# A change to a kernel

A Trainium2 kernel in raw Bass. Each change is traced through the code before it is run; then its result is given, and at the end why.

## The kernel

This version passes the check below. Parts that the changes do not touch are left out, as marked.

~~~python
import math
from collections import namedtuple
from contextlib import ExitStack, contextmanager
import numpy as np
import concourse.bass as bass
from concourse import mybir
P = 128
RING = 16
HALF = RING // 2
# ... lines 10 to 15 stand in the diff
FP32 = mybir.dt.float32
INT32 = mybir.dt.int32
ALU = mybir.AluOpType
ACT = mybir.ActivationFunctionType
AXX = mybir.AxisListType.X
ENGINES = mybir.ALL_ENGINES
def sizes(nodes, edges):
    tiles = math.ceil(edges / P / RING) * RING
    blocks = 2 * math.ceil((nodes + P) / P / 2)
# ... lines 25 to 28 left out
def phase(nc, *names):
    sems = {n: nc.alloc_semaphore(name=f"{n}_{nc.next_id()}") for n in names}
    with nc.Block() as block:
        yield block, namedtuple("Semaphores", list(sems))(**sems)
    nc.clear_and_free_semaphores(list(sems.values()))
    nc.all_engine_barrier(sem_only=True)
# ... lines 35 to 41 left out
def tiles_of(stack, nc):
    def sbuf(name, shape, dtype=FP32):
        return stack.enter_context(nc.sbuf_tensor(f"{name}_{nc.next_id()}", shape, dtype))
    def psum(name, shape=(P, 512), dtype=FP32):
        return stack.enter_context(nc.psum_tensor(f"{name}_{nc.next_id()}", list(shape), dtype))
    return sbuf, psum
def aggregate(nc, g, table, features, weights, heads, first_pass, softmax=False):
# ... lines 49 to 52 left out
    batches = RING // BATCH
    loops = g.tiles // RING
    with ExitStack() as stack:
        sbuf, psum = tiles_of(stack, nc)
        rows = sbuf("rows", [P, RING, table.shape[1]])
# ... lines 58 to 63 left out
        onehots = sbuf("onehots", [P, ONEHOTS, P])
        index = sbuf("index", [P, RING], INT32)
        sums = [[psum(f"sums{h}{c}") for c in range(chunks)] for h in range(2)]
        z_sums = [psum(f"z_sums{h}") for h in range(2)] if softmax else []
        gathered_names = [f"gathered{k}" for k in range(RING)]
        with phase(nc, "index_ready", "issued", "landed", "scaled", "onehot_ready", "summed", "added", "own",
# ... lines 70 to 132 left out
            def _(dve):
# ... lines 134 to 176 left out
                def add(h, base, summed, before):
# ... lines 178 to 183 left out
                    if softmax:
                        last = nc.vector.tensor_tensor(g.z[:, window], g.z[:, window], z_sums[h][0:heads, 0:P],
# ... lines 186 to 196 left out
                with dve.Fori(0, loops) as i:
# ... lines 198 to 200 left out
                    bases = list(bases)
                    for batch in range(batches):
# ... lines 203 to 208 left out
                        if batch == 0:
                            add(1, bases[0], i * batches + batches, i * 2 + 1)
                        if batch == 2:
                            add(0, bases[1], i * batches + (batches + HALF // BATCH), i * 2 + 2)
# ... lines 213 to 218 stand in the diff
        parts = 2 * HALF // COPIES
        zeros = sbuf("zeros", [P, (g.blocks + 1) * g.features // parts])
        x_window = sbuf("x_window", [P, 2, g.features])
        source_row = sbuf("source_row", [P, 2, HALF, P], INT32)
        values = sbuf("values", [P, 2, HALF, 3])
        onehots = sbuf("onehots", [P, BUFS, P])
# ... lines 225 to 228 left out
        index = sbuf("index", [P, 2, HALF], INT32)
        cross = sbuf("cross", [P, BUFS, P])
        rows = sbuf("rows", [P, HALF, g.features])
# ... lines 232 to 235 left out
        with phase(nc, "zeroed", "x_loaded0", "x_loaded1", "row_loaded0", "row_loaded1", "own", "index_ready",
# ... lines 237 to 336 left out
            def _(dve):
# ... lines 338 to 364 left out
                with dve.Fori(0, g.tiles // RING) as i:
                    for h in range(2):
                        base = dve.value_load(g.half_base[0:1, bass.ds(i * 2 + (h + 1), 1)], min_val=0,
                                              max_val=(g.blocks - 1) * P)
                        for k in range(HALF):
# ... lines 370 to 373 left out
                            nc.vector.tensor_scalar(same_source[:, b, :], source_row[:, h, k, :],
                                                    g.source_float[:, tile],
                                                    g.edge_values[:, tile, 0:1].rearrange("p a v -> p (a v)"),
                                                    ALU.is_equal, ALU.mult).then_inc(s.matrices, 1)
                        index_half(i, 1 - h, h)
                        window = bass.ds(base, P)
                        dve.wait_ge(s.crossed, i * RING + (BUFS + HALF * (h + 1)))
# ... lines 381 to 392 stand in the diff
                def _(dve):
                    nc.vector.tensor_scalar(offset[:], offset[:], float(P), None, ALU.subtract)
                    nc.vector.tensor_scalar(base_float[:], base_float[:], float(P),
                                            float((g.blocks - 1) * P), ALU.add, ALU.min).then_inc(s.moved, 1)
# ... lines 397 to 411 stand in the diff
        count[0] += 1
        instruction.then_inc(sem, 1)
        engine.wait_ge(sem, count[0])
    link.count = count
    return link
def inverse_root(nc, link, value, root, scratch):
    link(nc.vector.reciprocal(root[:], root[:]))
    link(nc.vector.tensor_tensor(scratch[:], root[:], root[:], ALU.mult))
# ... lines 420 to 425 stand in the diff
        iota_int = sbuf("iota_int", [P, P], INT32)
        lane_int = sbuf("lane_int", [P, 1], INT32)
# ... lines 428 to 433 left out
        chunk_before = sbuf("chunk_before", [P, g.tiles], INT32)
        attribute = sbuf("attribute", [P, g.tiles])
        weight = sbuf("weight", [P, g.tiles])
# ... lines 437 to 443 stand in the diff
        hid = t.L3_gnn_mw2.shape[0]
        with phase(nc, "loaded", "x_loaded", "iota", "own", "relu", "added", "gated", "kept",
                   "turned", "wide", "stored") as (block, s):
            @block.sync
            def _(sync):
                for out, dram in ((g.source[:, 0:g.tiles], t.src_tile),
# ... lines 450 to 455 left out
                    sync.dma_start(out, dram).then_inc(s.loaded, 16)
# ... lines 457 to 469 left out
            def _(pool):
                nc.gpsimd.iota(iota_int[:], [[1, P]], base=0, channel_multiplier=0).then_inc(s.iota, 1)
                nc.gpsimd.iota(lane_int[:], [[0, 1]], base=0, channel_multiplier=1).then_inc(s.iota, 1)
# ... lines 473 to 494 left out
            def _(dve):
# ... lines 496 to 524 left out
                nc.vector.tensor_reduce(small[:, 2:3], g.reset[:], AXX, ALU.min).then_inc(s.kept, 1)
                dve.wait_ge(s.turned, 1)
                nc.vector.tensor_copy(g.keep_row[:], turned[0:8, P:2 * P])
# ... lines 528 to 533 stand in the diff
                    if k == 0:
                        nc.vector.tensor_scalar(gate[:], hidden[:, 0, :], mlp[:, 2 * hid:2 * hid + 1], None,
                                                ALU.mult).then_inc(s.added, 1)
                    else:
                        dve.wait_ge(s.added, k)
                        nc.vector.scalar_tensor_tensor(
                            gate[:], hidden[:, k % 2, :], mlp[:, 2 * hid + k:2 * hid + k + 1], gate[:],
                            ALU.mult, ALU.add).then_inc(s.added, 1)
def degrees(nc, g, histogram):
    with ExitStack() as stack:
        sbuf, psum = tiles_of(stack, nc)
# ... lines 545 to 549 left out
        values = psum("values")[:, 0:3 * g.blocks].rearrange("p (b v) -> p b v", v=3)
        ends = psum("ends")[:, 0:3 * g.blocks].rearrange("p (b v) -> p b v", v=3)
# ... lines 552 to 562 left out
            def _(act):
                act.wait_ge(s.degree, 1)
                nc.scalar.activation(g.root_degree[:], degree[:], ACT.Sqrt).then_inc(s.rooted, 1)
# ... lines 566 to 589 left out
    first, op0, op1 = (g.reset, ALU.add, ALU.max) if largest else (g.keep, ALU.mult, ALU.add)
    row_first = g.reset_row if largest else g.keep_row
    with ExitStack() as stack:
        sbuf, psum = tiles_of(stack, nc)
        ends = sbuf("ends", [P, columns])
        row = sbuf("row", [columns, P + 1])
        carry = sbuf("carry", [P, columns])
        turned = psum("turned")
# ... lines 598 to 623 left out
        sbuf, _ = tiles_of(stack, nc)
        rows = sbuf("rows", [P, RING, heads])
        index = sbuf("index", [P, RING], INT32)
# ... lines 627 to 654 left out
def store_edges(nc, g, pairs):
    with phase(nc, "stored") as (block, s):
        @block.sync
        def _(sync):
            for dram, tile in pairs:
                sync.dma_start(dram, tile, allow_slow_non_contiguous=True).then_inc(s.stored, 16)
            sync.wait_ge(s.stored, 16 * len(pairs))
# ... lines 662 to 664 left out
        def _(pool):
            for b in range(g.blocks):
                nc.gpsimd.indirect_dma_start(
                    out[:, b, :], None, edges,
                    bass.IndirectOffsetOnAxis(ap=g.last_edge[:, b:b + 1], axis=0)).then_inc(s.gathered, 16)
            pool.wait_ge(s.gathered, 16 * g.blocks)
# ... lines 671 to 685 left out
        sbuf, psum = tiles_of(stack, nc)
# ... lines 687 to 691 left out
        turned = psum("turned")
# ... lines 693 to 730 left out
            def _(dve):
                nc.vector.memset(g.z, 1.0)
# ... lines 733 to 737 left out
            spread = sbuf("spread", [P, g.tiles, heads])
# ... lines 739 to 753 left out
                def _(act):
                    act.wait_ge(s.exponents, 1)
                    own = g.alpha_self[:, :, 0:heads]
                    nc.scalar.activation(own, own, ACT.Exp)
            to_edges(nc, g, a_dst, heads, scratch[heads], spread, filled)
            lay_out_weights(nc, g, filled, None, spread, heads, planes)
        aggregate_windows(nc, g, table, features, g.alpha, heads, softmax=True)
        normalisers(nc, g, heads)
def normalisers(nc, g, heads):
    banks, per_bank = 4, 4
    with ExitStack() as stack:
        _, psum = tiles_of(stack, nc)
        turned = [psum(f"turned{n}") for n in range(banks)]
# ... lines 767 to 789 left out
        sbuf, psum = tiles_of(stack, nc)
# ... lines 791 to 793 left out
        spread = whole[:, 0:size].rearrange("p (i v) -> p i v", v=both)
# ... lines 795 to 824 left out
            def _(dve):
                link = linker(dve, s.own)
                link(nc.vector.tensor_tensor(logit[:], logit[:], pair[:, :, 0:heads], ALU.add))
                link(nc.vector.scalar_tensor_tensor(logit[:], logit[:], 0.2, logit[:], ALU.mult, ALU.max))
                nc.vector.tensor_tensor(logit[:], logit[:], pair[:, :, heads:both], ALU.subtract
                                        ).then_inc(s.logits, 1)
            @block.scalar
            def _(act):
                nc.scalar.activation(node_self[:], node_self[:], ACT.Exp)
                act.wait_ge(s.logits, 1)
                nc.scalar.activation(logit[:], logit[:], ACT.Exp).then_inc(s.exponents, 1)
# ... lines 836 to 840 left out
            def _(dve):
                link = linker(dve, s.own)
                link(nc.vector.tensor_tensor(node[:], node[:], mask, ALU.mult))
                link(nc.vector.tensor_tensor(node[:], node[:], node_self[:], ALU.add))
                link(nc.vector.reciprocal(node_one[:], node[:]))
                link(nc.vector.tensor_tensor(g.alpha_self[:, :, 0:heads], node_self[:], node_one[:], ALU.mult))
# ... lines 847 to 849 left out
    rows = max(r for r in range(1, P + 1) if g.tiles % r == 0)
    groups = g.tiles // rows
    spare = spare[:].rearrange("p i v -> p (i v)")
    product = spare[:, 0:heads * g.tiles].rearrange("p (h i) -> p h i", h=heads)
    with ExitStack() as stack:
        sbuf, psum = tiles_of(stack, nc)
        by_tile = sbuf("by_tile", [rows, heads, groups, P])
        turned = [psum(f"turned{n}") for n in range(BUFS)]
# ... lines 858 to 869 left out
            def _(pe):
                pe.wait_ge(s.loaded, 16 * heads)
                for n, (h, k) in enumerate(jobs):
                    if n >= BUFS:
                        pe.wait_ge(s.copied, n - BUFS + 1)
                    nc.tensor.matmul(turned[n % BUFS][:, 0:rows], by_tile[:, h, k, :],
                                     g.identity[0:rows, 0:rows], start=True, stop=True).then_inc(s.turned, 1)
# ... lines 877 to 896 left out
    own_rows = spec.own is not None and not both
    turn = spec.own is not None and spec.finish != "last"
# ... lines 899 to 903 left out
    def nodes(i, j, count=1):
# ... lines 905 to 908 left out
        sbuf, psum = tiles_of(stack, nc)
# ... lines 910 to 927 left out
        turned = [psum(f"turned{n}") for n in range(depth)]
        product = [psum(f"product{n}") for n in range(2)]
# ... lines 930 to 1191 left out
    def nodes(i, j, count=1):
# ... lines 1193 to 1196 left out
        sbuf, psum = tiles_of(stack, nc)
# ... lines 1198 to 1201 left out
        mean = sbuf("mean", [P, g.blocks])
        variance = sbuf("variance", [P, g.blocks])
        spread = sbuf("spread", [P, g.blocks])
        root = sbuf("root", [P, g.blocks])
        turned = [psum(f"turned{n}") for n in range(depth)]
        product = [psum(f"product{n}") for n in range(2)]
# ... lines 1208 to 1323 left out
def load(nc, *pairs):
    with phase(nc, "loaded") as (block, s):
        @block.sync
        def _(sync):
            for tile, dram in pairs:
                sync.dma_start(tile, dram, allow_slow_non_contiguous=True).then_inc(s.loaded, 16)
            sync.wait_ge(s.loaded, 16 * len(pairs))
def by_rows(weight):
    return weight.rearrange("(c p) n -> p c n", p=min(P, weight.shape[0]))
def on_all(bias):
    return bias.unsqueeze(0).to_broadcast([P, bias.shape[0]])
def attention_factor(nc, factor, weight, att_src, att_dst, stack):
    heads, share = att_src.shape
    n = heads * share
    sbuf, _ = tiles_of(stack, nc)
    with ExitStack() as inner:
        sbuf, _ = tiles_of(inner, nc)
# ... lines 1341 to 1344 left out
            def _(sync):
                sync.dma_start(factor[:, :, 0:n], by_rows(weight)).then_inc(s.loaded, 16)
                for k, a in enumerate((att_src, att_dst)):
                    sync.dma_start(att[:, k, :], a.rearrange("h c -> (h c)").unsqueeze(0).to_broadcast([P, n])
                                   ).then_inc(s.loaded, 16)
# ... lines 1350 to 1359 left out
def build_program(nc, t, output):
    nodes, features, edges = t.nodes, t.x.shape[1], t.edges
    tiles, blocks = sizes(nodes, edges)
    g = Graph()
    g.nodes, g.features, g.tiles, g.blocks = nodes, features, tiles, blocks
    padded, slots = blocks * P, tiles * P
    heads, hidden = t.L1_gnn_att_src1.shape
    def dram(name, shape):
        return nc.dram_tensor(name, shape, FP32, kind="Internal").ap()
    g.half_offset_dram = dram("half_offset_dram", [P, tiles])
    g.half_base_float_dram = dram("half_base_float_dram", [1, tiles // HALF])
    g.source_flat, g.x_dram = t.src_flat, t.x
    support = [dram(f"support{n}", [padded + P, features]) for n in range(COPIES)]
    spare = dram("spare", [HALF, 2, P, P])
# ... lines 1374 to 1380 stand in the diff
    planes = dram("planes", [heads, slots])
    with ExitStack() as stack:
        sbuf, _ = tiles_of(stack, nc)
        g.source = sbuf("source", [P, tiles + RING], INT32)
        g.source_chunk = sbuf("source_chunk", [P, tiles + RING], INT32)
        g.edge_values = sbuf("edge_values", [P, tiles, 3])
        g.half_base = sbuf("half_base", [1, tiles // HALF + 1], INT32)
        g.half_base_float = sbuf("half_base_float", [1, tiles // HALF])
        g.half_last_window = sbuf("half_last_window", [1, 1], INT32)
        g.half_offset = sbuf("half_offset", [P, tiles])
# ... lines 1391 to 1393 left out
        g.keep = sbuf("keep", [P, tiles])
# ... lines 1395 to 1397 left out
        g.iota = sbuf("iota", [P, P])
        g.identity = sbuf("identity", [P, P])
        g.x = sbuf("x", [P, blocks, features])
        g.stats = sbuf("stats", [P, blocks, 6])
        g.weight_sum = sbuf("weight_sum", [P, blocks])
        g.root_degree = sbuf("root_degree", [P, blocks])
# ... lines 1404 to 1409 left out
        edge_weight = g.edge_values[:, :, 0:1].rearrange("p i a -> p a i")
        gate = g.edge_values[:, :, 1:2].rearrange("p i a -> p a i")
        def scoped():
            inner = ExitStack()
            return inner, tiles_of(inner, nc)[0]
        def spec(**fields):
            base = dict(features=features, own=None, heads=0, factor=None, feature_bias=None, rectify=False,
                        columns=features, bias=None, store=None, stored_columns=features)
            base.update(fields)
            return namedtuple("Spec", list(base))(**base)
        set_up(nc, g, t)
        zero_scratch(nc, g, scratch)
        inner, part = scoped()
# ... lines 1423 to 1431 stand in the diff
            load(nc, (top[:], by_rows(t.L0_gnn_W[0:features, :])), (bottom[:], by_rows(t.L0_gnn_W[features:, :])),
                 (bias[:], on_all(t.L0_gnn_b)))
            combine(nc, g, spec(own="x", support=support, factor=[top, bottom], bias=bias, finish="relu"))
# ... lines 1435 to 1440 left out
            def _(dve):
                nc.vector.memset(g.alpha[:, :, tiles:tiles + BATCH], 0.0)
        inner, part = scoped()
# ... lines 1444 to 1450 left out
        inner, part = scoped()
# ... lines 1452 to 1461 left out
        inner, part = scoped()
        with inner:
# ... lines 1464 to 1466 left out
            factor = part("factor", [hidden, 1, features])
            feature_bias, bias = part("feature_bias", [hidden, 1]), part("bias", [P, features])
            load(nc, (factor[:], by_rows(t.L1_gnn_Wf)), (feature_bias[:], t.L1_gnn_b2.unsqueeze(1)),
                 (bias[:], on_all(t.L1_gnn_bf)))
            combine(nc, g, spec(own=rows2, features=hidden, heads=1, factor=[factor], feature_bias=feature_bias,
                                bias=bias, finish="add"))
# ... lines 1473 to 1504 stand in the diff
        most = max(scratch)
        zeros = sbuf("zeros", [P, g.tiles * most])
        with phase(nc, "zeroed", "stored") as (block, s):
            @block.vector
            def _(dve):
                nc.vector.memset(zeros[:], 0.0).then_inc(s.zeroed, 1)
            @block.sync
            def _(sync):
                sync.wait_ge(s.zeroed, 1)
                for n, dram in scratch.items():
                    sync.dma_start(dram.rearrange("(p i) v -> p (i v)", p=P), zeros[:, 0:g.tiles * n]
                                   ).then_inc(s.stored, 16)
                sync.wait_ge(s.stored, 16 * len(scratch))
# ... lines 1518 to 1522 left out
    nodes, edges = inputs["x"].shape[0], inputs["src"].shape[0]
    tiles, blocks = sizes(nodes, edges)
# ... lines 1525 to 1532 left out
    before = np.concatenate([np.full(1, -1, dst.dtype), dst[:-1]])
# ... lines 1534 to 1538 left out
                  weight_tile=by_tile(pad(inputs["edge_weight"], 0)),
# ... lines 1540 to 1548 left out
    t.update(nodes=inputs["x"].shape[0], edges=inputs["src"].shape[0])
    output = nc.dram_tensor("out", inputs["x"].shape, FP32, kind="ExternalOutput").ap()
# ... lines 1551 to 1553 left out
~~~

## The check

Each version is built for the chip and then run in the instruction-level simulator with its race detector on. The run must end, and the outputs must be finite and agree with the reference within bounds. A version can fail by a data race, a semaphore race, a deadlock, NaN or inf, wrong values, a read of memory that it has not written, or a refusal by the build. The simulator fills memory that was never written with NaN and refuses most reads of bytes that still belong to an earlier tile.

## Change 1, to the kernel above

~~~diff
--- before.py
+++ after.py
@@ -10,6 +10,8 @@
 BUFS = 4
 BATCH = 4
 ONEHOTS = 8
+AHEAD = 16
+WITHIN = 2
 COPIES = 4
 BIG = 1e30
 WIDEST = 60.0
@@ -213,6 +215,410 @@
                 final = dve.value_load(g.half_base[0:1, g.tiles // HALF:g.tiles // HALF + 1], min_val=0,
                                        max_val=(g.blocks - 1) * P)
                 add(1, final, (g.tiles + RING) // BATCH, 2 * loops + 1)
+class Normalised:
+    names = ("stats_ready", "mean_ready", "variance_ready", "rooted", "inverted", "squared", "corrected",
+             "root_ready", "normal_ready")
+    def __init__(self, nc, g, sbuf):
+        self.nc, self.g = nc, g
+        self.stats, self.mean = sbuf("stats", [P, 6]), sbuf("mean", [P, 2])
+        self.spread, self.root = sbuf("spread", [P, 1]), sbuf("root", [P, 1])
+        self.inverse, self.square = sbuf("inverse", [P, 1]), sbuf("square", [P, 1])
+        self.normal = sbuf("normal", [P, g.features])
+    def act(self, act, s, b):
+        act.wait_ge(s.variance_ready, b + 1)
+        self.nc.scalar.activation(self.root[:], self.spread[:], ACT.Sqrt).then_inc(s.rooted, 1)
+    def dve(self, dve, s, b):
+        vector, x = self.nc.vector, x_of(self.g, b)
+        vector.bn_stats(self.stats[:], x).then_inc(s.stats_ready, 1)
+        dve.wait_ge(s.stats_ready, b + 1)
+        dve.sem_inc(s.issued, 1)
+        vector.bn_aggr(self.mean[:], self.stats[:]).then_inc(s.mean_ready, 1)
+        dve.wait_ge(s.mean_ready, b + 1)
+        vector.tensor_scalar(self.spread[:], self.mean[:, 1:2], 1e-5, None, ALU.add).then_inc(s.variance_ready, 1)
+        dve.wait_ge(s.rooted, b + 1)
+        vector.reciprocal(self.inverse[:], self.root[:]).then_inc(s.inverted, 1)
+        dve.wait_ge(s.inverted, b + 1)
+        vector.scalar_tensor_tensor(self.square[:], self.inverse[:], self.spread[:], self.inverse[:],
+                                    ALU.mult, ALU.mult).then_inc(s.squared, 1)
+        dve.wait_ge(s.squared, b + 1)
+        vector.tensor_scalar(self.square[:], self.square[:], -0.5, 1.5, ALU.mult, ALU.add).then_inc(s.corrected, 1)
+        dve.wait_ge(s.corrected, b + 1)
+        vector.tensor_tensor(self.inverse[:], self.inverse[:], self.square[:], ALU.mult).then_inc(s.root_ready, 1)
+        dve.wait_ge(s.root_ready, b + 1)
+        vector.tensor_scalar(self.normal[:], x, self.mean[:, 0:1], self.inverse[:], ALU.subtract, ALU.mult
+                             ).then_inc(s.normal_ready, 1)
+def nodes_of(b, count=P):
+    return bass.ds(b * P, count)
+def block_of(b):
+    return bass.ds(b, 1)
+def x_of(g, b):
+    return g.x[:, block_of(b), :].rearrange("p a f -> p (a f)")
+def by_chunk(bank):
+    return bank[:, 0:2 * P].rearrange("p (c n) -> p c n", c=2)
+def copy_sums(block, act, s, b, runs, zeros):
+    act.wait_ge(s.added, runs)
+    act.wait_ge(s.multiplied, b + 1)
+    act.sem_inc(s.landed, 1)
+    here = block.g.acc[:, :, nodes_of(b)]
+    block.nc.scalar.copy(block.sums[:], here).then_inc(s.sums_ready, 1)
+    act.wait_ge(s.sums_ready, b + 1)
+    act.sem_inc(s.landed, 1)
+    block.nc.scalar.copy(here, zeros).then_inc(s.cleared, 1)
+class ScaledBlock:
+    names = ("loaded", "own_loaded", "turned", "left_ready", "multiplied", "used", "finished", "stored")
+    def __init__(self, nc, g, sbuf, psum, own, factor, bias, store):
+        self.nc, self.g, self.own, self.store = nc, g, own, store
+        self.factor_dram, self.bias_dram = factor, bias
+        self.factor, self.bias = sbuf("factor", [P, 2, g.features]), sbuf("bias", [P, g.features])
+        self.own_rows, self.left = sbuf("own_rows", [P, g.features]), sbuf("left", [P, 2, P])
+        self.biased, self.out = sbuf("biased", [P, g.features]), sbuf("out", [P, g.features])
+        self.turned, self.product = psum("turned"), psum("product")
+    def sync_start(self, sync, s):
+        sync.dma_start(self.own_rows[:], self.own[0:P, :]).then_inc(s.own_loaded, 16)
+        sync.dma_start(self.factor[:], by_rows(self.factor_dram)).then_inc(s.loaded, 16)
+        sync.dma_start(self.bias[:], on_all(self.bias_dram)).then_inc(s.loaded, 16)
+        sync.sem_inc(s.stored, 16)
+    def sync(self, sync, s, b, final=False):
+        if not final:
+            sync.wait_ge(s.turned, b + 2)
+            sync.dma_start(self.own_rows[:], self.own[nodes_of(b + 1), :]).then_inc(s.own_loaded, 16)
+        sync.wait_ge(s.finished, b + 2)
+        sync.dma_start(self.store[nodes_of(b), :], self.out[:]).then_inc(s.stored, 16)
+    def sync_end(self, sync, s):
+        sync.wait_ge(s.stored, 16 * (self.g.blocks + 1))
+    def pe_start(self, pe, s):
+        pe.sem_inc(s.turned, 1)
+        pe.sem_inc(s.multiplied, 1)
+        pe.wait_ge(s.loaded, 32)
+    def pe_first(self, pe, s, b, runs):
+        matmul, identity = self.nc.tensor.matmul, self.g.identity[:]
+        pe.wait_ge(s.own_loaded, b * 16 + 16)
+        pe.wait_ge(s.added, runs)
+        pe.wait_ge(s.left_ready, b + 1)
+        for c in range(2):
+            to = by_chunk(self.turned)[:, c, :]
+            matmul(to, self.own_rows[:, c * P:(c + 1) * P], identity, start=c == 0, stop=False)
+            done = matmul(to, identity, self.g.acc[:, c, nodes_of(b)], start=False, stop=c == 1)
+        done.then_inc(s.turned, 1)
+    def pe_second(self, pe, s, b):
+        pe.wait_ge(s.left_ready, b + 2)
+        pe.wait_ge(s.used, b + 1)
+        for c in range(2):
+            done = self.nc.tensor.matmul(self.product[:, 0:self.g.features], self.left[:, c, :], self.factor[:, c, :],
+                                         start=c == 0, stop=c == 1)
+        done.then_inc(s.multiplied, 1)
+    def pe_third(self, pe, s, b):
+        pass
+    def act_start(self, act, s):
+        act.sem_inc(s.left_ready, 1)
+        act.sem_inc(s.finished, 1)
+    def act_first(self, act, s, b, runs, zeros):
+        act.wait_ge(s.turned, b + 2)
+        act.wait_ge(s.multiplied, b + 1)
+        self.nc.scalar.activation(self.left[:], by_chunk(self.turned), ACT.Relu).then_inc(s.left_ready, 1)
+        self.nc.scalar.copy(self.g.acc[:, :, nodes_of(b)], zeros).then_inc(s.cleared, 1)
+    def act_second(self, act, s, b):
+        act.wait_ge(s.used, b + 2)
+        act.wait_ge(s.stored, b * 16 + 16)
+        act.sem_inc(s.landed, 1)
+        self.nc.scalar.activation(self.out[:], self.biased[:], ACT.Copy,
+                                  scale=self.g.root_degree[:, block_of(b)]).then_inc(s.finished, 1)
+    def dve_start(self, dve, s):
+        dve.sem_inc(s.used, 1)
+        dve.wait_ge(s.loaded, 32)
+    def dve_first(self, dve, s, b):
+        pass
+    def dve_second(self, dve, s, b):
+        dve.wait_ge(s.multiplied, b + 2)
+        dve.wait_ge(s.finished, b + 1)
+        self.nc.vector.scalar_tensor_tensor(self.biased[:], self.product[:, 0:self.g.features],
+                                            self.g.root_degree[:, block_of(b)], self.bias[:],
+                                            ALU.mult, ALU.add).then_inc(s.used, 1)
+class WeightedBlock:
+    names = ("loaded", "sums_ready", "multiplied", "used", "turned", "x_ready", "left_ready", "projected", "biased",
+             "finished", "stored", "kept", *Normalised.names)
+    def __init__(self, nc, g, sbuf, psum, factor, bias, keep, next_factor, next_bias, store):
+        self.nc, self.g, self.keep, self.store = nc, g, keep, store
+        self.drams = factor, bias, next_factor, next_bias
+        self.factor, self.bias = sbuf("factor", [P, 2, g.features]), sbuf("bias", [P, g.features])
+        self.next_factor, self.next_bias = sbuf("next_factor", [P, 2, g.features]), sbuf("next_bias", [P, g.features])
+        self.sums, self.left = sbuf("sums", [P, 2, P]), sbuf("left", [P, 2, P])
+        self.biased_rows = sbuf("biased", [P, g.features])
+        self.out = sbuf("out", [P, g.features])
+        self.product, self.turned, self.projected = psum("product"), psum("turned"), psum("projected")
+        self.normalised = Normalised(nc, g, sbuf)
+    def sync_start(self, sync, s):
+        for n, (tile, dram) in enumerate(zip((self.factor, self.bias, self.next_factor, self.next_bias), self.drams)):
+            sync.dma_start(tile[:], on_all(dram) if n % 2 else by_rows(dram)).then_inc(s.loaded, 16)
+        sync.sem_inc(s.stored, 16)
+    def sync(self, sync, s, b, final=False):
+        sync.wait_ge(s.x_ready, b + 2)
+        sync.dma_start(self.keep[nodes_of(b), :], x_of(self.g, b)).then_inc(s.kept, 16)
+        sync.wait_ge(s.finished, b + 2)
+        sync.dma_start(self.store[nodes_of(b), :], self.out[:]).then_inc(s.stored, 16)
+    def sync_end(self, sync, s):
+        sync.wait_ge(s.stored, 16 * (self.g.blocks + 1))
+        sync.wait_ge(s.kept, 16 * self.g.blocks)
+    def pe_start(self, pe, s):
+        pe.sem_inc(s.multiplied, 1)
+        pe.sem_inc(s.turned, 1)
+        pe.sem_inc(s.projected, 1)
+        pe.wait_ge(s.loaded, 64)
+    def pe_first(self, pe, s, b, runs):
+        matmul, to = self.nc.tensor.matmul, self.product[:, 0:self.g.features]
+        pe.wait_ge(s.used, b + 1)
+        pe.wait_ge(s.sums_ready, b + 1)
+        for c in range(2):
+            matmul(to, self.sums[:, c, :], self.factor[:, c, :], start=c == 0, stop=False)
+        matmul(to, self.g.identity[:], x_of(self.g, b), start=False, stop=True).then_inc(s.multiplied, 1)
+    def pe_second(self, pe, s, b):
+        pe.wait_ge(s.normal_ready, b + 1)
+        pe.wait_ge(s.left_ready, b + 1)
+        for c in range(2):
+            part = self.normalised.normal[:, c * P:(c + 1) * P]
+            done = self.nc.tensor.matmul(by_chunk(self.turned)[:, c, :], part, self.g.identity[:],
+                                         start=True, stop=True)
+        done.then_inc(s.turned, 1)
+    def pe_third(self, pe, s, b):
+        pe.wait_ge(s.left_ready, b + 2)
+        pe.wait_ge(s.biased, b + 1)
+        for c in range(2):
+            done = self.nc.tensor.matmul(self.projected[:, 0:self.g.features], self.left[:, c, :],
+                                         self.next_factor[:, c, :], start=c == 0, stop=c == 1)
+        done.then_inc(s.projected, 1)
+    def act_start(self, act, s):
+        act.sem_inc(s.x_ready, 1)
+        act.sem_inc(s.left_ready, 1)
+        act.sem_inc(s.finished, 1)
+    def act_first(self, act, s, b, runs, zeros):
+        copy_sums(self, act, s, b, runs, zeros)
+        self.normalised.act(act, s, b)
+    def act_second(self, act, s, b):
+        act.wait_ge(s.normal_ready, b + 1)
+        act.sem_inc(s.landed, 1)
+        self.nc.scalar.copy(x_of(self.g, b), self.normalised.normal[:]).then_inc(s.x_ready, 1)
+        act.wait_ge(s.turned, b + 2)
+        act.wait_ge(s.projected, b + 1)
+        self.nc.scalar.copy(self.left[:], by_chunk(self.turned)).then_inc(s.left_ready, 1)
+        act.wait_ge(s.biased, b + 2)
+        act.wait_ge(s.stored, b * 16 + 16)
+        act.sem_inc(s.landed, 1)
+        self.nc.scalar.activation(self.out[:], self.biased_rows[:], ACT.Copy,
+                                  scale=self.g.root_degree[:, block_of(b)]).then_inc(s.finished, 1)
+    def dve_start(self, dve, s):
+        dve.sem_inc(s.used, 1)
+        dve.sem_inc(s.biased, 1)
+        dve.wait_ge(s.loaded, 64)
+    def dve_first(self, dve, s, b):
+        x = x_of(self.g, b)
+        dve.wait_ge(s.turned, b + 1)
+        dve.wait_ge(s.x_ready, b + 1)
+        dve.wait_ge(s.multiplied, b + 2)
+        self.nc.vector.scalar_tensor_tensor(x, self.bias[:], self.g.weight_sum[:, block_of(b)],
+                                            self.product[:, 0:self.g.features], ALU.mult, ALU.add).then_inc(s.used, 1)
+        dve.wait_ge(s.used, b + 2)
+        dve.sem_inc(s.issued, 1)
+        self.normalised.dve(dve, s, b)
+    def dve_second(self, dve, s, b):
+        dve.wait_ge(s.projected, b + 2)
+        dve.wait_ge(s.finished, b + 1)
+        self.nc.vector.tensor_tensor(self.biased_rows[:], self.projected[:, 0:self.g.features], self.next_bias[:],
+                                     ALU.add).then_inc(s.biased, 1)
+class LastBlock:
+    names = ("own_loaded", "sums_ready", "multiplied", "used", "kept", *Normalised.names)
+    def __init__(self, nc, g, sbuf, psum, own, output):
+        self.nc, self.g, self.own, self.output = nc, g, own, output
+        self.own_rows, self.product = sbuf("own_rows", [P, g.features]), psum("product")
+        self.sums = sbuf("sums", [P, 2, P])
+        self.normalised = Normalised(nc, g, sbuf)
+    def sync_start(self, sync, s):
+        sync.dma_start(self.own_rows[:], self.own[0:P, :]).then_inc(s.own_loaded, 16)
+        sync.sem_inc(s.kept, 16)
+    def sync(self, sync, s, b, final=False):
+        if not final:
+            sync.wait_ge(s.multiplied, b + 2)
+            sync.dma_start(self.own_rows[:], self.own[nodes_of(b + 1), :]).then_inc(s.own_loaded, 16)
+        count = P if not isinstance(b, int) else min(P, max(0, self.g.nodes - b * P))
+        if count:
+            sync.wait_ge(s.normal_ready, b + 1)
+            sync.dma_start(self.output[nodes_of(b, count), :], self.normalised.normal[0:count, :]
+                           ).then_inc(s.kept, 16)
+    def sync_end(self, sync, s):
+        sync.wait_ge(s.kept, 16 * (math.ceil(self.g.nodes / P) + 1))
+    def pe_start(self, pe, s):
+        pe.sem_inc(s.multiplied, 1)
+    def pe_first(self, pe, s, b, runs):
+        matmul, identity, to = self.nc.tensor.matmul, self.g.identity[:], self.product[:, 0:self.g.features]
+        pe.wait_ge(s.own_loaded, b * 16 + 16)
+        pe.wait_ge(s.used, b + 1)
+        pe.wait_ge(s.sums_ready, b + 1)
+        matmul(to, identity, self.own_rows[:], start=True, stop=False)
+        for c in range(2):
+            done = matmul(self.product[:, c * P:(c + 1) * P], self.sums[:, c, :], identity, start=False, stop=c == 1)
+        done.then_inc(s.multiplied, 1)
+    def pe_second(self, pe, s, b):
+        pass
+    def pe_third(self, pe, s, b):
+        pass
+    def act_start(self, act, s):
+        pass
+    def act_first(self, act, s, b, runs, zeros):
+        copy_sums(self, act, s, b, runs, zeros)
+        self.normalised.act(act, s, b)
+    def act_second(self, act, s, b):
+        pass
+    def dve_start(self, dve, s):
+        dve.sem_inc(s.used, 1)
+    def dve_first(self, dve, s, b):
+        x = x_of(self.g, b)
+        dve.wait_ge(s.kept, (b if not isinstance(b, int) else min(b, math.ceil(self.g.nodes / P))) * 16 + 16)
+        dve.wait_ge(s.multiplied, b + 2)
+        self.nc.vector.scalar_tensor_tensor(x, self.product[:, 0:self.g.features], self.g.root_degree[:, block_of(b)],
+                                            x, ALU.mult, ALU.add).then_inc(s.used, 1)
+        dve.wait_ge(s.used, b + 2)
+        dve.sem_inc(s.issued, 1)
+        self.normalised.dve(dve, s, b)
+    def dve_second(self, dve, s, b):
+        pass
+def edge_pass(nc, g, table, weights, clear, kind, **fields):
+    loops, batches = g.tiles // RING, RING // BATCH
+    with ExitStack() as stack:
+        sbuf, psum = tiles_of(stack, nc)
+        rows = sbuf("rows", [P, RING, g.features])
+        onehots = sbuf("onehots", [P, AHEAD, P])
+        index = sbuf("index", [P, RING], INT32)
+        zeros = sbuf("zeros", [P, 2, P])
+        banks = [psum(f"bank{h}") for h in range(2)]
+        ends = kind(nc, g, sbuf, psum, **fields)
+        gathered_names = [f"gathered{k}" for k in range(RING)]
+        with phase(nc, "index_ready", "issued", "landed", "onehot_ready", "summed", "added", "cleared",
+                   *ends.names, *gathered_names) as (block, s):
+            gathered = s[-RING:]
+            @block.gpsimd
+            def _(pool):
+                with pool.Fori(0, loops) as i:
+                    for k in range(RING):
+                        if k % HALF == 0:
+                            pool.wait_ge(s.index_ready, i * 2 + (k // HALF + 1))
+                        if k % BATCH == 0:
+                            pool.wait_ge(s.summed, i * batches + (k // BATCH + 1))
+                            pool.sem_inc(s.issued, 1)
+                        nc.gpsimd.indirect_dma_start(
+                            rows[:, k, :], None, table,
+                            bass.IndirectOffsetOnAxis(ap=index[:, k:k + 1], axis=0),
+                        ).then_inc(gathered[k], 16)
+            @block.sync
+            def _(sync):
+                ends.sync_start(sync, s)
+                with sync.Fori(0, loops - WITHIN) as b:
+                    ends.sync(sync, s, b)
+                for b in range(loops - WITHIN, g.blocks):
+                    ends.sync(sync, s, b, b == g.blocks - 1)
+                ends.sync_end(sync, s)
+            @block.scalar
+            def _(act):
+                def next_indices(i, half):
+                    for k in range(half * HALF, (half + 1) * HALF):
+                        act.wait_ge(gathered[k], i * 16 + 16)
+                    act.sem_inc(s.landed, 1)
+                    nc.scalar.copy(index[:, half * HALF:(half + 1) * HALF],
+                                   g.source[:, bass.ds(i * RING + (RING + half * HALF), HALF)]
+                                   ).then_inc(s.index_ready, 1)
+                for half in range(2):
+                    nc.scalar.copy(index[:, half * HALF:(half + 1) * HALF],
+                                   g.source[:, half * HALF:(half + 1) * HALF]).then_inc(s.index_ready, 1)
+                ends.act_start(act, s)
+                act.wait_ge(s.cleared, 1)
+                for i in range(WITHIN):
+                    next_indices(i, 0)
+                    next_indices(i, 1)
+                with act.Fori(WITHIN, loops) as i:
+                    ends.act_first(act, s, i - WITHIN, i * 2 + 2, zeros[:])
+                    next_indices(i, 0)
+                    next_indices(i, 1)
+                    ends.act_second(act, s, i - WITHIN)
+                for b in range(loops - WITHIN, g.blocks):
+                    ends.act_first(act, s, b, 2 * loops + 2, zeros[:])
+                    ends.act_second(act, s, b)
+            @block.tensor
+            def _(pe):
+                pe.sem_inc(s.summed, batches)
+                def multiply(i, k):
+                    h, first, final = k // HALF, k % HALF == 0, k % HALF == HALF - 1
+                    if first:
+                        pe.wait_ge(s.added, i * 2 + (h + 1))
+                    pe.wait_ge(gathered[k], i * 16 + 16)
+                    if k % BATCH == 0:
+                        pe.wait_ge(s.onehot_ready, i * batches + (k // BATCH + 1))
+                    for c in range(2):
+                        done = nc.tensor.matmul(by_chunk(banks[h])[:, c, :], rows[:, k, c * P:(c + 1) * P],
+                                                onehots[:, k, :], start=first and c == 0, stop=final and c == 1)
+                    if k % BATCH == BATCH - 1:
+                        done.then_inc(s.summed, 1)
+                for i in range(WITHIN):
+                    for k in range(RING):
+                        multiply(i, k)
+                ends.pe_start(pe, s)
+                with pe.Fori(WITHIN, loops) as i:
+                    for k in range(RING):
+                        multiply(i, k)
+                        if k == 3:
+                            ends.pe_first(pe, s, i - WITHIN, i * 2 + 2)
+                        if k == 9:
+                            ends.pe_second(pe, s, i - WITHIN)
+                        if k == 13:
+                            ends.pe_third(pe, s, i - WITHIN)
+                for b in range(loops - WITHIN, g.blocks):
+                    ends.pe_first(pe, s, b, 2 * loops + 2)
+                    ends.pe_second(pe, s, b)
+                    ends.pe_third(pe, s, b)
+            @block.vector
+            def _(dve):
+                def make(i, half):
+                    for k in range(half * HALF, (half + 1) * HALF):
+                        if k % BATCH == 0:
+                            dve.wait_ge(s.summed, i * batches + (k // BATCH + 1))
+                        tile = bass.ds(i * RING + k, 1)
+                        made = nc.vector.tensor_scalar(onehots[:, k, :], g.iota[:], g.half_offset[:, tile],
+                                                       weights[:, 0, tile], ALU.is_equal, ALU.mult)
+                        if k % BATCH == BATCH - 1:
+                            made.then_inc(s.onehot_ready, 1)
+                def add(h, base, summed, before):
+                    here = g.acc[:, :, bass.ds(base, P)]
+                    dve.wait_ge(s.summed, summed)
+                    dve.wait_ge(s.added, before)
+                    nc.vector.tensor_tensor(here, here, by_chunk(banks[h]), ALU.add).then_inc(s.added, 1)
+                def bases(i):
+                    _, values = nc.values_load_multi_w_load_instructions(
+                        g.half_base[0:1, bass.ds(i * 2, 2)], engines=[mybir.EngineType.DVE], min_val=0,
+                        max_val=(g.blocks - 1) * P, skip_runtime_bounds_check_because="a destination, or clamped")
+                    return list(values)
+                def turn(i, base, b=None):
+                    make(i, 0)
+                    add(1, base[0], i * batches + batches, i * 2 + 1)
+                    if b is not None:
+                        ends.dve_first(dve, s, b)
+                    make(i, 1)
+                    if b is not None:
+                        dve.wait_ge(s.cleared, b + 2)
+                    add(0, base[1], i * batches + (batches + HALF // BATCH), i * 2 + 2)
+                    if b is not None:
+                        ends.dve_second(dve, s, b)
+                nc.vector.memset(zeros[:], 0.0).then_inc(s.cleared, 1)
+                if clear:
+                    nc.vector.memset(g.acc[:], 0.0)
+                nc.vector.memset(banks[1][:, 0:2 * P], 0.0).then_inc(s.added, 1)
+                for i in range(WITHIN):
+                    turn(i, bases(i))
+                ends.dve_start(dve, s)
+                with dve.Fori(WITHIN, loops) as i:
+                    turn(i, bases(i), i - WITHIN)
+                final = dve.value_load(g.half_base[0:1, g.tiles // HALF:g.tiles // HALF + 1], min_val=0,
+                                       max_val=(g.blocks - 1) * P)
+                add(1, final, g.tiles // BATCH + batches, 2 * loops + 1)
+                for b in range(loops - WITHIN, g.blocks):
+                    ends.dve_first(dve, s, b)
+                    ends.dve_second(dve, s, b)
 def scatter_by_source(nc, g, support, spare, histogram, first_pass):
     with ExitStack() as stack:
         sbuf, psum = tiles_of(stack, nc)
@@ -381,12 +787,17 @@
                         dve.wait_ge(s.counted, i * 2 + (h + 2))
                         nc.vector.tensor_tensor(histogram[:, window], histogram[:, window],
                                                 counts_bank[h][0:3, 0:P], ALU.add).then_inc(s.counted, 1)
-def windows(nc, g, one_pass, tables):
-    one_pass(True)
-    offset, base_float, base, offset_dram, base_float_dram, last_window = tables
-    wide = nc.values_load(last_window[0:1, 0:1], engines=ENGINES, min_val=0, max_val=g.blocks - 1,
+def windows(nc, g, one_pass, first_always=True, before=None, after=None):
+    if first_always:
+        one_pass(True)
+    offset, base_float, base = g.half_offset, g.half_base_float, g.half_base
+    wide = nc.values_load(g.half_last_window[0:1, 0:1], engines=ENGINES, min_val=0, max_val=g.blocks - 1,
                           skip_runtime_bounds_check_because="destinations are below blocks * 128")
     with nc.If(wide > 0):
+        if not first_always:
+            with nc.Fori(0, 1):
+                before()
+                one_pass(True)
         with nc.Fori(1, wide + 1):
             with phase(nc, "moved") as (block, s):
                 @block.vector
@@ -397,15 +808,17 @@
                     dve.wait_ge(s.moved, 1)
                     nc.vector.tensor_copy(base[:, 1:], base_float[:])
             one_pass(False)
-        load(nc, (offset[:], offset_dram[:]), (base_float[:], base_float_dram[:]))
+        load(nc, (offset[:], g.half_offset_dram[:]), (base_float[:], g.half_base_float_dram[:]))
         with phase(nc) as (block, s):
             @block.vector
             def _(dve):
                 nc.vector.tensor_copy(base[:, 1:], base_float[:])
+        if not first_always:
+            after()
+def again_if_uneven(nc, g, table, weights, before, after):
+    windows(nc, g, lambda first: aggregate(nc, g, table, g.features, weights, 1, first), False, before, after)
 def aggregate_windows(nc, g, table, features, weights, heads, softmax=False):
-    windows(nc, g, lambda first: aggregate(nc, g, table, features, weights, heads, first, softmax),
-            (g.half_offset, g.half_base_float, g.half_base, g.half_offset_dram, g.half_base_float_dram,
-             g.half_last_window))
+    windows(nc, g, lambda first: aggregate(nc, g, table, features, weights, heads, first, softmax))
 def linker(engine, sem):
     count = [0]
     def link(instruction):
@@ -420,6 +833,8 @@
     link(nc.vector.tensor_tensor(scratch[:], scratch[:], value[:], ALU.mult))
     link(nc.vector.tensor_scalar(scratch[:], scratch[:], -0.5, 1.5, ALU.mult, ALU.add))
     link(nc.vector.tensor_tensor(root[:], root[:], scratch[:], ALU.mult))
+def groups_after(g):
+    return g.tiles // RING - WITHIN
 def set_up(nc, g, t):
     with ExitStack() as stack:
         sbuf, psum = tiles_of(stack, nc)
@@ -437,7 +852,8 @@
         hidden = sbuf("hidden", [P, 2, g.tiles])
         gate = sbuf("gate", [P, g.tiles])
         mlp = sbuf("mlp", [P, 25])
-        widest = sbuf("widest", [1, 1])
+        widest, uneven = sbuf("widest", [1, 1]), sbuf("uneven", [1, 1])
+        lead = sbuf("lead", [1, groups_after(g)])
         small = sbuf("small", [P, 5])
         turned = psum("turned")
         groups = g.tiles // HALF
@@ -528,6 +944,11 @@
                 nc.vector.tensor_copy(g.reset_row[:], turned[0:8, 2 * P:3 * P])
                 link(nc.vector.tensor_reduce(widest[:], turned[0:1, 3 * P:4 * P], AXX, ALU.max))
                 link(nc.vector.tensor_scalar(widest[:], widest[:], 1.0 / P, 0.5 / P - 0.5, ALU.mult, ALU.add))
+                link(nc.vector.scalar_tensor_tensor(lead[:], g.iota[0:1, 0:groups_after(g)], float(-P),
+                                                    g.half_base_float[0:1, 2 * WITHIN::2], ALU.mult, ALU.add))
+                link(nc.vector.tensor_reduce(uneven[:], lead[:], AXX, ALU.min))
+                link(nc.vector.tensor_scalar(uneven[:], uneven[:], P - 0.5, None, ALU.is_lt))
+                link(nc.vector.tensor_tensor(widest[:], widest[:], uneven[:], ALU.max))
                 nc.vector.tensor_copy(g.half_last_window[:], widest[:])
                 for k in range(hid):
                     dve.wait_ge(s.relu, k + 1)
@@ -1374,7 +1795,7 @@
     rows1, rows2 = dram("gat_rows1", [padded, features + heads]), dram("gat_rows2", [padded, hidden + 1])
     x_part = dram("x_part", [heads, blocks, features])
     logits1, logits2 = dram("gat_logits1", [padded, heads]), dram("gat_logits2", [padded, 1])
-    norm2 = dram("norm2", [padded, features])
+    norm2, norm3 = dram("norm2", [padded, features]), dram("norm3", [padded, features])
     gcn = [dram(f"gcn_rows{n}", [padded, features]) for n in range(3)]
     scratch = {n: dram(f"scratch{n}", [slots, n]) for n in (2 * heads, heads, 2, 1)}
     segment = {n: dram(f"segment{n}", [slots, n]) for n in (heads, 1)}
@@ -1423,9 +1844,7 @@
         with inner:
             with ExitStack() as first:
                 histogram = tiles_of(first, nc)[0]("histogram", [3, padded])
-                windows(nc, g, lambda first: scatter_by_source(nc, g, support, spare, histogram, first),
-                        (g.half_offset, g.half_base_float, g.half_base, g.half_offset_dram,
-                         g.half_base_float_dram, g.half_last_window))
+                windows(nc, g, lambda first: scatter_by_source(nc, g, support, spare, histogram, first))
                 degrees(nc, g, histogram)
             top, bottom = part("top", [P, 2, features]), part("bottom", [P, 2, features])
             bias = part("bias", [P, features])
@@ -1473,32 +1892,41 @@
         norm_store = [(norm2.rearrange("(b p) f -> p b f", p=P)[:, b:min(b + 10, blocks), :],
                        g.x[:, b:min(b + 10, blocks), :], min(b + 10, blocks)) for b in range(0, blocks, 10)]
         project(nc, g, spec(finish="norm", norm_stores=norm_store))
-        inner, part = scoped()
-        with inner:
-            g.acc = part("acc", [P, 2, padded])
-            aggregate_windows(nc, g, norm2, features, edge_weight, 1)
-            factor, bias = part("factor", [P, 2, features]), part("bias", [P, features])
-            load(nc, (factor[:], by_rows(t.L2_gnn_weight)), (bias[:], on_all(t.L2_gnn_bias)))
-            combine(nc, g, spec(factor=[factor], bias=bias, finish="weight_sum"))
-        inner, part = scoped()
-        with inner:
-            factor, bias = part("factor", [P, 2, features]), part("bias", [P, features])
-            g.acc = part("acc", [P, 2, padded])
-            load(nc, (factor[:], by_rows(t.L3_gnn_W1)), (bias[:], on_all(t.L3_gnn_b1)))
-            project(nc, g, spec(factor=factor, bias=bias, store=gcn[0], finish="scale"))
-            for n, (w, b) in enumerate(((t.L3_gnn_W2, t.L3_gnn_b2), (t.L3_gnn_W3, t.L3_gnn_b3))):
-                aggregate_windows(nc, g, gcn[n], features, gate, 1)
-                load(nc, (factor[:], by_rows(w)), (bias[:], on_all(b)))
-                combine(nc, g, spec(own=gcn[n], factor=[factor], bias=bias, rectify=True, store=gcn[n + 1],
-                                    finish="scale"))
-            aggregate_windows(nc, g, gcn[2], features, gate, 1)
-            combine(nc, g, spec(own=gcn[2], finish="last"))
         full, rest = nodes // P, nodes % P
         out_stores = [(output[b * P:min(b + 8, full) * P, :].rearrange("(b p) f -> p b f", p=P),
                        g.x[:, b:min(b + 8, full), :], min(b + 8, full)) for b in range(0, full, 8)]
         if rest:
             out_stores.append((output[full * P:nodes, :], g.x[0:rest, full, :], full + 1))
-        project(nc, g, spec(finish="norm", norm_stores=out_stores))
+        def by_block(table):
+            return table.rearrange("(b p) f -> p b f", p=P)
+        def weighted_again():
+            inner, part = scoped()
+            with inner:
+                factor, bias = part("factor", [P, 2, features]), part("bias", [P, features])
+                load(nc, (factor[:], by_rows(t.L2_gnn_weight)), (bias[:], on_all(t.L2_gnn_bias)))
+                combine(nc, g, spec(factor=[factor], bias=bias, finish="weight_sum"))
+                load(nc, (factor[:], by_rows(t.L3_gnn_W1)), (bias[:], on_all(t.L3_gnn_b1)))
+                project(nc, g, spec(factor=factor, bias=bias, store=gcn[0], finish="scale"))
+            store_edges(nc, g, [(by_block(norm3), g.x[:])])
+        def scaled_again(n, weight, bias_dram):
+            inner, part = scoped()
+            with inner:
+                factor, bias = part("factor", [P, 2, features]), part("bias", [P, features])
+                load(nc, (factor[:], by_rows(weight)), (bias[:], on_all(bias_dram)))
+                combine(nc, g, spec(own=gcn[n], factor=[factor], bias=bias, rectify=True, store=gcn[n + 1],
+                                    finish="scale"))
+        def last_again():
+            combine(nc, g, spec(own=gcn[2], finish="last"))
+            project(nc, g, spec(finish="norm", norm_stores=out_stores))
+        g.acc = sbuf("acc", [P, 2, padded])
+        edge_pass(nc, g, norm2, edge_weight, True, WeightedBlock, factor=t.L2_gnn_weight, bias=t.L2_gnn_bias,
+                  keep=norm3, next_factor=t.L3_gnn_W1, next_bias=t.L3_gnn_b1, store=gcn[0])
+        again_if_uneven(nc, g, norm2, edge_weight, lambda: load(nc, (g.x[:], by_block(norm2))), weighted_again)
+        for n, (w, b) in enumerate(((t.L3_gnn_W2, t.L3_gnn_b2), (t.L3_gnn_W3, t.L3_gnn_b3))):
+            edge_pass(nc, g, gcn[n], gate, False, ScaledBlock, own=gcn[n], factor=w, bias=b, store=gcn[n + 1])
+            again_if_uneven(nc, g, gcn[n], gate, lambda: None, lambda n=n, w=w, b=b: scaled_again(n, w, b))
+        edge_pass(nc, g, gcn[2], gate, False, LastBlock, own=gcn[2], output=output)
+        again_if_uneven(nc, g, gcn[2], gate, lambda: load(nc, (g.x[:], by_block(norm3))), last_again)
 def zero_scratch(nc, g, scratch):
     with ExitStack() as stack:
         sbuf, _ = tiles_of(stack, nc)
~~~

### Trace

1. Hunks in order.
 - Constants `AHEAD` = 16 and `WITHIN` = 2.
 - `Normalised`, helpers, `ScaledBlock`, `WeightedBlock`, `LastBlock` and `edge_pass` are new. They add SBUF tiles, PSUM tiles `bank0/1`, `product`, `turned`, `projected`, and semaphores such as `added`, `cleared`, `turned`, `used`.
 - `windows` reads its tables from `g`, and can put the first pass inside the `If`. `again_if_uneven` uses that.
 - `set_up` gains `uneven` and `lead`, folded into `widest`.
 - `norm3` is a new DRAM table.
 - The tail of `build_program` swaps aggregate, combine and project for three kinds of `edge_pass`, each with a fallback. `g.acc` moves to the outer scope.

2. Main ring. PE runs `pe.sem_inc(s.summed, batches)`, so `summed` starts at 4; each ring adds 4. At i=0, Pool waits 1..4 and passes, and `make` likewise. At i=5, k=8, both wait 23, which is batch 2 of ring 4: exactly the last reader of those `rows` and `onehots` slots. `onehots[:, k, :]` uses k 0..15 of 16. `index_ready` starts at 2 and ring i asks for 2i+1 and 2i+2, supplied by `next_indices(i-1, ...)`, which waits for all eight gathers of its half. `g.source` has `tiles + RING` columns, so the last read fits.

3. `added`: the memset of `banks[1]` gives 1; ring i waits 2i+1 then 2i+2, ending at 2·loops+1; `final` gives 2·loops+2. The tail blocks wait for just that number. The final `summed` value is tiles/4+4, and `g.tiles // BATCH + batches` agrees. PE refills `bank0` after 2i+1 and `bank1` after 2i+2, each after the DVE add that read it.

4. Accumulation bits: `start=first and c == 0`. The Trainium skill on PSUM says such a first matmul clears the bits of the whole 2 KiB bank over its quadrants, so chunk 1 with start False overwrites on its first write and adds afterwards. `ScaledBlock.pe_first` uses the same form. `WeightedBlock.pe_second` starts both chunks, but neither accumulates, and only bits are cleared. In `LastBlock` the first matmul covers all 256 columns. Five banks at most are held, out of 8.

5. Is block b complete when consumed? At ring i=b+2, ACT or PE waits `added` ≥ 2i+2, so all halves before ring i are in. `lead[b]` is half_base_float[4+2b] − 128b; `half_base[:, 1:]` is its copy, so this is the base of ring i's half 0. A value below 127.5 sets `uneven` to 1 and the `If` runs. Otherwise later windows begin at 128(b+1) or beyond, given ascending bases. That closes the even case. In the uneven case the results are recomputed in `again_if_uneven` from `norm2`, `gcn[n]` or `norm3`.

6. Accesses to `acc`: could DVE's add hit block b while PE or ACT is using it? After `add(1, ...)`, DVE waits `s.cleared, b + 2` before `add(0, ...)`. `cleared` is 1 from the zeros memset, ACT waits for that, then adds one per block. For b=0 the wait is 2, the first ACT clear, which itself follows the copy (`sums_ready`) or PE's read (`turned`). Ordered, even if windows overlap. The later passes use `clear=False`: every block 0..blocks−1 is cleared by ACT. After a fallback `acc` may be stale, but the flag is the same for each pass, so that pass is recomputed also.

7. Deadlock, `WeightedBlock`, ring i: DVE makes half 0, adds, waits `multiplied` b+2. PE reaches k=3 with half 0 of onehots, then needs `sums_ready`, given by ACT after `added` 2i+2. DVE goes on to `variance_ready`; ACT gives `rooted`; DVE writes `normal` and makes half 1. PE k=9 waits `normal_ready`. ACT passes `next_indices`, whose gathers need only the previous ring's `summed` and `index_ready`, then `turned` and `left_ready`. PE k=13 waits `left_ready` b+2; DVE takes `projected`; ACT stores `out`. `add(0)` needs 4i+6, PE's k=7, before any of those. No cycle. The scaled order (k=3 turn, ACT relu, k=9 multiply, DVE, ACT) resolves likewise.

8. Buffers reused per block. `normal`: rewriting at b+1 is behind `turned` b+2 and `x_ready` b+2 (PE and ACT readers), or `kept` 16b+32 in `LastBlock`. `spread` is behind `rooted`; `root` behind a later `variance_ready`, after DVE's reciprocal in FIFO order. `own_rows` is reloaded after `turned` or `multiplied` b+2. `out` is behind `stored` 16b+16, with the preset 16. `sums` is behind `multiplied` b+1, `left` behind `multiplied`/`projected`, `biased` behind `finished` b+1. Same-engine reads after writes have waits: `stats_ready`, `mean_ready`, `inverted`, `squared`, `corrected`, `root_ready`, `used`. The skill warns the DRAIN does not protect these; the semaphores do.

9. Semaphore races. `stored` has one DMA in flight, since block b's store follows `finished`, which followed the previous count. `own_loaded` is alike. `kept` in `WeightedBlock` may have several in flight, but only the full total is waited on. `issued` is raised by Pool and DVE, but no wait uses it. `cleared` has two writers, serialised by `act.wait_ge(s.cleared, 1)`.

10. Values. relu is taken before scaling: relu(S)·W times `root_degree`, plus bias, times `root_degree`; that equals scaling first, if the factor is positive. `LastBlock` adds product times `root_degree` to x, which holds norm3 after the first pass. Output counts: in the dynamic loop P rows, tail `min(P, max(0, ...))`; the wait on `kept` is capped at ceil(nodes/P), matching. That needs loops−2 ≤ nodes//128; the sizes are not printed.

11. Operands: DVE reads at most one PSUM tensor per instruction. GpSimd touches none. `bn_stats` takes 256 columns. `g.iota[0:1, 0:groups_after(g)]` needs loops ≤ 130. The writers of `half_base_float` and `g.iota` in `set_up` lie in lines left out. `edge_pass` needs about 36 KiB beside `x` and `acc`; the total cannot be formed.

12. Forecast: no printed line yields a fault. The riskiest access is the clear and re-add of `acc`, closed by `dve.wait_ge(s.cleared, b + 2)`. Remaining doubt lies in space and unseen sizes. A pass is expected.

Verdict before the run: it passes the check (chance of passing: 75 in 100).

### Result

The version passed the check. It also gave the right result on a Trainium2 chip.

## Why change 1 passed

A near version was refused by the build:

~~~text
AssertionError: a register-held lhsT / LDWEIGHTS address is not supported with float32 operands
  line 1906, in build_program: edge_pass(nc, g, norm2, edge_weight, True, WeightedBlock, factor=t.L2_gnn_weight, bias=t.L2_gnn_bias,
  line 530, in edge_pass: @block.tensor
  line 553, in _: ends.pe_first(pe, s, i - WITHIN, i * 2 + 2)
  line 362, in pe_first: done = matmul(to, self.g.acc[:, c, nodes_of(b)], self.factor[:, c, :], start=False, stop=c == 1)
~~~

From that version to this one (the hunks that bear on the fault; 10 others are left out):

~~~diff
--- before.py
+++ after.py
@@ -224,4 +224,5 @@
         self.spread, self.root = sbuf("spread", [P, 1]), sbuf("root", [P, 1])
         self.inverse, self.square = sbuf("inverse", [P, 1]), sbuf("square", [P, 1])
+        self.normal = sbuf("normal", [P, g.features])
     def act(self, act, s, b):
         act.wait_ge(s.variance_ready, b + 1)
@@ -244,5 +246,5 @@
         vector.tensor_tensor(self.inverse[:], self.inverse[:], self.square[:], ALU.mult).then_inc(s.root_ready, 1)
         dve.wait_ge(s.root_ready, b + 1)
-        vector.tensor_scalar(x, x, self.mean[:, 0:1], self.inverse[:], ALU.subtract, ALU.mult
+        vector.tensor_scalar(self.normal[:], x, self.mean[:, 0:1], self.inverse[:], ALU.subtract, ALU.mult
                              ).then_inc(s.normal_ready, 1)
 def nodes_of(b, count=P):
@@ -254,4 +256,13 @@
 def by_chunk(bank):
     return bank[:, 0:2 * P].rearrange("p (c n) -> p c n", c=2)
+def copy_sums(block, act, s, b, runs, zeros):
+    act.wait_ge(s.added, runs)
+    act.wait_ge(s.multiplied, b + 1)
+    act.sem_inc(s.landed, 1)
+    here = block.g.acc[:, :, nodes_of(b)]
+    block.nc.scalar.copy(block.sums[:], here).then_inc(s.sums_ready, 1)
+    act.wait_ge(s.sums_ready, b + 1)
+    act.sem_inc(s.landed, 1)
+    block.nc.scalar.copy(here, zeros).then_inc(s.cleared, 1)
 class ScaledBlock:
     names = ("loaded", "own_loaded", "turned", "left_ready", "multiplied", "used", "finished", "stored")
@@ -332,5 +343,6 @@
         self.factor, self.bias = sbuf("factor", [P, 2, g.features]), sbuf("bias", [P, g.features])
         self.next_factor, self.next_bias = sbuf("next_factor", [P, 2, g.features]), sbuf("next_bias", [P, g.features])
-        self.left, self.biased_rows = sbuf("left", [P, 2, P]), sbuf("biased", [P, g.features])
+        self.sums, self.left = sbuf("sums", [P, 2, P]), sbuf("left", [P, 2, P])
+        self.biased_rows = sbuf("biased", [P, g.features])
         self.out = sbuf("out", [P, g.features])
         self.product, self.turned, self.projected = psum("product"), psum("turned"), psum("projected")
@@ -355,17 +367,14 @@
     def pe_first(self, pe, s, b, runs):
         matmul, to = self.nc.tensor.matmul, self.product[:, 0:self.g.features]
-        pe.wait_ge(s.added, runs)
         pe.wait_ge(s.used, b + 1)
-        pe.sem_inc(s.issued, 1)
-        matmul(to, self.g.identity[:], x_of(self.g, b), start=True, stop=False)
+        pe.wait_ge(s.sums_ready, b + 1)
         for c in range(2):
-            done = matmul(to, self.g.acc[:, c, nodes_of(b)], self.factor[:, c, :], start=False, stop=c == 1)
-        done.then_inc(s.multiplied, 1)
+            matmul(to, self.sums[:, c, :], self.factor[:, c, :], start=c == 0, stop=False)
+        matmul(to, self.g.identity[:], x_of(self.g, b), start=False, stop=True).then_inc(s.multiplied, 1)
     def pe_second(self, pe, s, b):
         pe.wait_ge(s.normal_ready, b + 1)
         pe.wait_ge(s.left_ready, b + 1)
-        pe.sem_inc(s.issued, 1)
         for c in range(2):
-            part = self.g.x[:, block_of(b), c * P:(c + 1) * P].rearrange("p a f -> p (a f)")
+            part = self.normalised.normal[:, c * P:(c + 1) * P]
             done = self.nc.tensor.matmul(by_chunk(self.turned)[:, c, :], part, self.g.identity[:],
                                          start=True, stop=True)
@@ -413,11 +426,13 @@
                                      ALU.add).then_inc(s.biased, 1)
 class LastBlock:
-    names = ("own_loaded", "multiplied", "used", "kept", *Normalised.names)
+    names = ("own_loaded", "sums_ready", "multiplied", "used", "kept", *Normalised.names)
     def __init__(self, nc, g, sbuf, psum, own, output):
         self.nc, self.g, self.own, self.output = nc, g, own, output
         self.own_rows, self.product = sbuf("own_rows", [P, g.features]), psum("product")
+        self.sums = sbuf("sums", [P, 2, P])
         self.normalised = Normalised(nc, g, sbuf)
     def sync_start(self, sync, s):
         sync.dma_start(self.own_rows[:], self.own[0:P, :]).then_inc(s.own_loaded, 16)
+        sync.sem_inc(s.kept, 16)
     def sync(self, sync, s, b, final=False):
         if not final:
@@ -435,11 +451,9 @@
         matmul, identity, to = self.nc.tensor.matmul, self.g.identity[:], self.product[:, 0:self.g.features]
         pe.wait_ge(s.own_loaded, b * 16 + 16)
-        pe.wait_ge(s.added, runs)
         pe.wait_ge(s.used, b + 1)
-        pe.sem_inc(s.issued, 1)
+        pe.wait_ge(s.sums_ready, b + 1)
         matmul(to, identity, self.own_rows[:], start=True, stop=False)
         for c in range(2):
-            done = matmul(self.product[:, c * P:(c + 1) * P], self.g.acc[:, c, nodes_of(b)], identity,
-                          start=False, stop=c == 1)
+            done = matmul(self.product[:, c * P:(c + 1) * P], self.sums[:, c, :], identity, start=False, stop=c == 1)
         done.then_inc(s.multiplied, 1)
     def pe_second(self, pe, s, b):
@@ -449,8 +463,6 @@
     def act_start(self, act, s):
         pass
-    def act_first(self, act, s, b, zeros):
-        act.wait_ge(s.multiplied, b + 2)
-        act.sem_inc(s.landed, 1)
-        self.nc.scalar.copy(self.g.acc[:, :, nodes_of(b)], zeros)
+    def act_first(self, act, s, b, runs, zeros):
+        copy_sums(self, act, s, b, runs, zeros)
         self.normalised.act(act, s, b)
     def act_second(self, act, s, b):
@@ -587,4 +600,6 @@
                         ends.dve_first(dve, s, b)
                     make(i, 1)
+                    if b is not None:
+                        dve.wait_ge(s.cleared, b + 2)
                     add(0, base[1], i * batches + (batches + HALF // BATCH), i * 2 + 2)
                     if b is not None:
~~~

The place most easily broken is the stationary operand of the matmuls inside `with pe.Fori(WITHIN, loops) as i:`, where `b` is `i - WITHIN` and so a register value. The near version's message states the rule, which comes from the builder and not from a skill page: "a register-held lhsT / LDWEIGHTS address is not supported with float32 operands". It names `matmul(to, self.g.acc[:, c, nodes_of(b)], self.factor[:, c, :], ...)`.

Here `copy_sums` first has ScalarE copy that window with `block.nc.scalar.copy(block.sums[:], here)`, and PE takes `self.sums[:, c, :]` at a fixed address. The same form stood in `LastBlock`, now `self.sums` too. In `pe_second` a slice of `g.x` was stationary; now it is `self.normalised.normal`, which `tensor_scalar` writes directly. The build stopped at the first of the three, so refusal at the other two is not run.

The remaining register-held matmul inputs, `x_of(self.g, b)` and `acc` in `ScaledBlock.pe_first`, are moving operands beside a fixed `g.identity`; the build accepted them. The new copy is ordered: `act.wait_ge(s.added, runs)` and `act.wait_ge(s.multiplied, b + 1)` precede it, and PE waits `s.sums_ready, b + 1`. The clear that follows is kept from the next add by `dve.wait_ge(s.cleared, b + 2)`.

The trace in hindsight. Steps 5, 6 and 8 decided it: the two-ring lag with its `uneven` fallback, the `cleared` wait around `acc`, and the per-block buffer waits. The gap is step 11, which checked DVE and GpSimd operands but never asked which matmul inputs carry a register-held address in the stationary position, the point on which the near version was refused.

Step 11 left the space total open and step 10 the relation of `loops` to `nodes`; the pass settles both for the tested sizes. Step 6's recomputation after a fallback leans on `aggregate`, whose clearing lines are left out, and whether the tested inputs took that branch is not shown.

To carry over. When float32 matmuls move into a loop with a register index, check each stationary operand for a slice that depends on the index. A copy into a fixed tile meets the builder's rule, but then needs its own ready wait and reuse wait.
